# A change to a kernel

A Trainium2 kernel in raw Bass. Each change is traced through the code before it is run; then its result is given, and at the end why.

## The inputs

From the reference program:

~~~python
kernel_name = 'mk_seq_preln_d1_jaxref_r4_0dbe1c'
_drawn_inputs = setup_inputs
def setup_inputs(seed: int=0):
    np.random.seed(seed)
    _w = jnp.asarray
    def _L0_attn_setup():
        import jax, jax.numpy as jnp
        import numpy as np
        import math
        D_MODEL = 256
        NUM_HEADS = 16
        HEAD = D_MODEL // NUM_HEADS
        EPS = 1e-05
        def _layernorm(x, w, b):
            mean = jnp.mean(x, axis=-1, keepdims=True)
            var = jnp.var(x, axis=-1, keepdims=True)
            return (x - mean) * w / jnp.sqrt(var + EPS) + b
        key = jax.random.key(seed)
        ks = jax.random.split(key, 5)
        x = jax.random.normal(ks[0], (2, 512, D_MODEL), dtype=jnp.float32)
        wq = jax.random.uniform(ks[1], (NUM_HEADS, D_MODEL, HEAD), dtype=jnp.float32) * 0.02
        wk = jax.random.uniform(ks[2], (NUM_HEADS, D_MODEL, HEAD), dtype=jnp.float32) * 0.02
        wv = jax.random.uniform(ks[3], (NUM_HEADS, D_MODEL, HEAD), dtype=jnp.float32) * 0.02
        wo = jax.random.uniform(ks[4], (D_MODEL, D_MODEL), dtype=jnp.float32) * 0.02
        ln_w = jnp.ones((D_MODEL,), dtype=jnp.float32)
        ln_b = jnp.zeros((D_MODEL,), dtype=jnp.float32)
        return {'x': x, 'ln_w': ln_w, 'ln_b': ln_b, 'wq': wq, 'wk': wk, 'wv': wv, 'wo': wo}
    _L0_attn_in = _L0_attn_setup()
    def _L0_ffn_setup():
        import jax, jax.numpy as jnp
        import numpy as np
        B, T, E, C, H, G = (2, 512, 8, 256, 512, 16)
        key = jax.random.key(seed)
        ks = jax.random.split(key, 7)
        return {'hidden_states': jax.random.normal(ks[0], (B, T, C), jnp.float32), 'w_red': jax.random.normal(ks[1], (C, G), jnp.float32) * 0.02, 'wg': jax.random.normal(ks[2], (E, G), jnp.float32), 'W1': jax.random.normal(ks[3], (E, C, H), jnp.float32) * 0.02, 'b1': jax.random.normal(ks[4], (E, H), jnp.float32) * 0.02, 'W2': jax.random.normal(ks[5], (E, H, C), jnp.float32) * 0.02, 'b2': jax.random.normal(ks[6], (E, C), jnp.float32) * 0.02}
    _L0_ffn_in = _L0_ffn_setup()
    _d = {'L0_attn_x': _L0_attn_in['x'], 'L0_attn_ln_w': _L0_attn_in['ln_w'], 'L0_attn_ln_b': _L0_attn_in['ln_b'], 'L0_attn_wq': _L0_attn_in['wq'], 'L0_attn_wk': _L0_attn_in['wk'], 'L0_attn_wv': _L0_attn_in['wv'], 'L0_attn_wo': _L0_attn_in['wo'], 'L0_ffn_w_red': _L0_ffn_in['w_red'], 'L0_ffn_wg': _L0_ffn_in['wg'], 'L0_ffn_W1': _L0_ffn_in['W1'], 'L0_ffn_b1': _L0_ffn_in['b1'], 'L0_ffn_W2': _L0_ffn_in['W2'], 'L0_ffn_b2': _L0_ffn_in['b2']}
    _x0 = _d['L0_attn_x']
    _d['L0_attn_x'] = jax.random.normal(jax.random.fold_in(jax.random.key(seed), 1), (8, 1024, 256), dtype=_x0.dtype)
    del _x0
    return _d
def setup_inputs(seed=0):
    import zlib
    import numpy as np
    out = dict(_drawn_inputs(seed))
    spreads = {'L0_attn_ln_w': (1.0, 0.6), 'L0_attn_ln_b': (0.0, 0.404)}
    factors = {'L0_attn_wq': 8.0,
     'L0_attn_wk': 8.0,
     'L0_attn_wv': 8.0,
     'L0_attn_wo': 8.0,
     'L0_ffn_w_red': 7.83,
     'L0_ffn_wg': 7.818,
     'L0_ffn_W1': 7.767,
     'L0_ffn_b1': 64.0,
     'L0_ffn_W2': 7.547,
     'L0_ffn_b2': 200.0}
    for name, (base, spread) in spreads.items():
        noise = np.random.default_rng([zlib.crc32(name.encode()), seed]).standard_normal(out[name].shape)
        drawn = base * np.exp(spread * noise) if base else spread * noise
        out[name] = jnp.asarray(drawn.astype(out[name].dtype))
    for name, factor in factors.items():
        out[name] = (out[name] * factor).astype(out[name].dtype)
    return out
~~~

## The kernel

This version passes the check below. Parts that the changes do not touch are left out, as marked.

~~~python
from contextlib import ExitStack
import concourse.bass as bass
from concourse import mybir
P = 128
F32 = mybir.dt.float32
BF16 = mybir.dt.bfloat16
I32 = mybir.dt.int32
U32 = mybir.dt.uint32
ALU = mybir.AluOpType
ACT = mybir.ActivationFunctionType
X = mybir.AxisListType.X
B, S, D = 8, 1024, 256
H, HD = 16, 16
NTOK = B * S
DK = D // P
E, FF, RED = 8, 512, 16
FK = FF // P
EPS = 1e-5
CH = 512
CT = CH // P
NCH = NTOK // CH
PARTS = 3
GH = 4
GROUPS = B * H // GH
PAIRS = GROUPS // 2
ST = S // P
VW = 32
# ... lines 28 to 32 left out
REGION = NTOK + P
ROWW = D + 4
TILES = NTOK // P + E - 1
# ... lines 36 to 39 left out
def wait(eng, sem, value):
    if isinstance(value, int) and value <= 0:
        return
    eng.wait_ge(sem, value)
def wait_alone(eng, sem, value, passed):
    wait(eng, sem, value)
    if not isinstance(value, int):
        eng.sem_inc(passed, 1)
def load_stack(eng, stacks, group, blocks=range(6)):
    qparts, kparts, qst, kst, stack_in = stacks
    pair, h0 = group // 2, (group % 2) * GH * HD
    slot = group % STACKS
    heads = slice(h0, h0 + GH * HD)
    row = 0
    for part, times in Q_ROWS:
        for k in range(times):
# ... lines 56 to 58 left out
            eng.dma_start(qst[row:row + HD, slot].rearrange("e a h n -> e a (h n)"),
                          qparts[part, pair, group % 2].rearrange("a (e h) n -> e a (h n)", e=HD)
                          ).then_inc(stack_in[slot], 16)
            eng.dma_start(kst[row:row + HD, slot].rearrange("e h n -> e (h n)"),
                          kparts[k, pair, heads].rearrange("(e h) n -> e (h n)", e=HD)).then_inc(stack_in[slot], 16)
            row += HD
# ... lines 65 to 109 stand in the diff
            return ctx.enter_context(nc.sbuf_tensor(name, shape, dt))
        def sem(name):
            return ctx.enter_context(nc.semaphore(name))
        psum = ctx.enter_context(nc.psum_tensor("psum", [P, 8, 512], F32))
        c = dict(
            ident=sb("ident", [P, P]), identb=sb("identb", [P, P], BF16),
            mask=sb("mask", [P, P], BF16), below=sb("below", [P, P], BF16), ones=sb("ones", [P, P], BF16),
            lnw=sb("lnw", [P, DK]), lnb=sb("lnb", [P, DK]), minus_half=sb("minus_half", [P, CT]),
            counts=sb("counts", [P, E]), wr=sb("wr", [P, DK, E]), wo=sb("wo_sb", [P, DK, D]),
        )
        qst = sb("qst", [P, STACKS, 2, GH, CH], BF16)
        kst = sb("kst", [P, STACKS, GH, S], BF16)
# ... lines 122 to 130 stand in the diff
            mparts=sb("mparts", [P, 2, 4, GH * CT], BF16), mrest=sb("mrest", [P, 2, GH * CT]),
            mT=sb("mT", [PARTS * GH * CT, 2, P], BF16), causal=sb("causal", [P, S], BF16),
            masked_row=sb("masked_row", [P, 2, S], BF16), v_in=[sem(f"v_in{g}") for g in range(2)],
            causal_set=sem("causal_set"), v_columns_set=sem("v_columns_set"), pad_set=sem("pad_set"))
# ... lines 135 to 142 stand in the diff
        w2 = sb("w2_sb", [P, E * FK * D])
        b1s = sb("b1s", [P, E * FK])
        b2s = sb("b2s", [P, E * D])
        tile_row = sb("tile_row", [1, TILES], I32)
# ... lines 147 to 164 stand in the diff
            first[0](sp)
            second[0](sp)
            third[0](sp)
# ... lines 168 to 192 left out
def projections(nc, sem, psum, c, link, early, wo_in, x, ln_w, ln_b, wq, wk, wv, wo, w_red, wg,
                stacks, vrows, xz_dram):
    qparts, kparts, qst, kst, stack_in = stacks
    with ExitStack() as ctx:
        def sb(name, shape, dt=F32):
            return ctx.enter_context(nc.sbuf_tensor(name, shape, dt))
        ident, identb, mask, below, ones = c["ident"], c["identb"], c["mask"], c["below"], c["ones"]
# ... lines 200 to 226 left out
        router_in, router_dve, router_other = sem("router_in"), link["router_dve"], sem("router_other")
# ... lines 228 to 232 left out
        xz_out = link["xz_out"]
        turned, yT_ready = sem("turned"), sem("yT_ready")
        qk_ready, v_ready = sem("qk_ready"), sem("v_ready")
        part1, rest_ready, part2, part3 = sem("part1"), link["rest_ready"], sem("part2"), sem("part3")
# ... lines 237 to 239 left out
        def sync(sp):
# ... lines 241 to 244 left out
            def residual(i, u, load=True):
                wait(sp, xz_ready, lin(i, u, 2, 1, 1))
                sp.dma_start(xz_dram[lin(i, u, 2, 1)].rearrange("p (t d) -> p t d", d=D), xz[:, u]
                             ).then_inc(xz_out[u], 16)
                if load:
                    load_x(i + 1, u)
            def store(i, u, m):
                wait(sp, part3, lin(i, u, 2, 4, m + 1))
                pair = bass.ds(i + (m % 2) * B, 1)
                if m < 2:
                    for group in range(2):
                        dst = qparts[:, pair, group, u].rearrange("a o p n -> p (o a) n")
                        sp.dma_start(dst, parts[group * GH * HD:(group + 1) * GH * HD, u, m]).then_inc(parts_out[u], 16)
                else:
                    dst = kparts[:, pair, :, u * CH:(u + 1) * CH]
                    sp.dma_start(dst.rearrange("a o p n -> p (o a) n"), parts[:, u, m]).then_inc(parts_out[u], 16)
# ... lines 261 to 347 left out
        def vector(dve):
# ... lines 349 to 387 left out
            def normalised(i, u):
                wait(dve, rstd1_ready, lin(i, u, 2, 1, 1))
                wait(dve, yn_ready, lin(i, u, 2, 1, -1))
                for t in range(CT):
                    last = dve.tensor_scalar(z[:, u, t], xt[:, u, t], mv[:, u, t, 0:1], rstd1[:, u, t:t + 1],
                                             ALU.subtract, ALU.mult)
                last.then_inc(z_ready, 1)
            def residual(i, u):
# ... lines 396 to 431 left out
        def scalar(act):
# ... lines 433 to 453 left out
            def split(i, u, after=None, beyond=None):
# ... lines 455 to 457 left out
                def second(m):
                    wait(act, rest_ready, lin(i, u, 2, 4, m + 1))
                    act.activation(parts[:, u, m, 1], rest[:, m], ACT.Copy).then_inc(part2, 1)
# ... lines 461 to 494 left out
        def tensor(pe):
            pe.wait_ge(consts_set, 9)
            def turn_router():
                pe.wait_ge(router_dve, 4)
                pe.wait_ge(yT_ready, NCH)
# ... lines 500 to 548 left out
UNITS = [(0, j) for j in range(4)] + [(1, j) for j in range(8)]
NU = len(UNITS)
ITEMS = [(0, 0, 4), (1, 0, 4)] + [(i, h, 2) for i in (2, 3) for h in (0, 2)] + [
    (i, h, 1) for i in range(4, 8) for h in range(4)]
NI = len(ITEMS)
STACKS = 3
# ... lines 555 to 562 stand in the diff
PATTERN = ("FSFSSSFSWSFSSWFSSSFWSFSWFSSSFWSFSSFWSSFSWSFSSFSSFWSFSSSFWFSS"
           "SFWSFSSFSWFSSSW")
STREAM = [(0, 0, 1), (0, 1, 1), "m1", (0, 2, 1), (0, 3, 1), (1, 0, 1), (1, 1, 1), (1, 2, 1), (1, 3, 1), (2, 0,
          2), (2, 2, 1), (2, 3, 1), (3, 0, 4), (4, 0, 1), (4, 1, 1), (4, 2, 1), (4, 3, 1), (5, 0, 1), (5, 1,
          1), (5, 2, 1), (5, 3, 1), (6, 0, 1), (6, 1, 1), (6, 2, 1), (6, 3, 1), (7, 0, 1), (7, 1, 1), "m0",
          (7, 2, 1), (7, 3, 1), (8, 0, 1), (8, 1, 1), (8, 2, 1), (8, 3, 1), (9, 0, 1), (9, 1, 1), (9, 2, 1),
          (9, 3, 1), (10, 0, 2), (10, 2, 2), (11, 0, 4)]
# ... lines 570 to 576 stand in the diff
def whose(entry, group):
    return group + OWNER.get(entry, 0)
def number_steps():
    number = {}
    for group in range(-1, GROUPS):
        for entry in STREAM:
# ... lines 583 to 589 left out
def attention(nc, sem, psum, c, link, early, stacks, vrows, feed, tail, route, experts, resident, experts_in, wo_in):
    qparts, kparts, qst, kst, stack_in = stacks
    with ExitStack() as ctx:
        def sb(name, shape, dt=F32):
            return ctx.enter_context(nc.sbuf_tensor(name, shape, dt))
        identb, mask = c["identb"], c["mask"]
        vraw, vst, mneg, mparts, mrest, mT, causal, masked_row, v_in, causal_set, v_columns_set, pad_set = (
# ... lines 597 to 609 stand in the diff
                load_values(sp, early, vrows, group)
            def load_max(group, half):
# ... lines 612 to 622 stand in the diff
            for group in range(GROUPS):
# ... lines 624 to 630 stand in the diff
                if group + 2 < GROUPS:
# ... lines 632 to 652 stand in the diff
                wait(pool, pv_done, STRIPS * NU * (group - 1))
                wait(pool, v_in[group % 2], 16 * (group // 2 + 1))
                pool.tensor_copy(vst[:, group % 2].rearrange("p t (h w) -> p (t h) w", w=VW)[:, :, 0:HD],
                                 vraw[:, group % 2].rearrange("p t (h d) -> p (t h) d", d=HD)).then_inc(v_placed, 1)
# ... lines 657 to 668 left out
            def hide(group, n):
                wait(pool, step_taken, NUMBER[group, LAST_STEP[n]] + 1)
                part = pT[:, n % 3, :, 0:P]
                pool.affine_select(out=part, in_=part, compare_op=ALU.is_ge, fill=0.0, base=0,
                                   pattern=[[0, GH], [1, P]], channel_multiplier=-1).then_inc(masked, 1)
# ... lines 674 to 681 left out
            for group in range(GROUPS):
# ... lines 683 to 685 left out
                for kind in PATTERN:
                    if kind == "S":
                        entry = next(steps)
                        if entry in OWNER or entry != LAST_STEP[entry[0]]:
                            continue
# ... lines 691 to 706 stand in the diff
                act.dma_start(w2[:, e * FK * D:(e + 1) * FK * D].rearrange("p (k f) -> p k f", k=FK),
                              W2[e].rearrange("(k p) f -> p k f", p=P)).then_inc(experts_in, 16)
            def turned_max(group, half):
                number = NUMBER[group, "m%d" % half]
                wait(act, step_ready, STRIPS * (number + 1))
                wait(act, m_in[half], 16 * group)
                act.activation(mT[:, half], psum[0:PARTS * GH * CT, 4 + number % SB, 0:P], ACT.Copy
                               ).then_inc(step_taken, 1)
            def exponential(group, entry):
# ... lines 716 to 718 left out
                if h0 == 0:
                    wait(act, pv_done, STRIPS * (NU * group + n - 2))
                wait(act, step_ready, STRIPS * (number + 1))
                act.activation(pT[:, n % 3, h0:h0 + nh, 0:cols],
                               psum[:, 4 + number % SB, 0:nh * cols].rearrange("p (h n) -> p h n", h=nh), ACT.Exp,
                               scale=HD ** -0.5).then_inc(step_taken, 1)
            (W1, b1, W2, b2), (w1, b1s, w2, b2s) = experts, resident
            def load_biases():
                act.dma_start(b1s[:, :], b1.rearrange("e (k p) -> p (e k)", p=P), allow_slow_non_contiguous=True
                              ).then_inc(experts_in, 16)
                act.dma_start(b2s[:, :], b2.rearrange("(o e) f -> o (e f)", o=1).broadcast_to([P, E * D])
                              ).then_inc(experts_in, 16)
# ... lines 731 to 733 left out
            act.wait_ge(link["router_dve"], 10)
            for u in range(2):
                act.wait_ge(link["xz_out"][u], 16 * (NCH // 2))
                act.wait_ge(link["parts_out"][u], 96 * (NCH // 2))
                act.wait_ge(link["v_out"][u], 32 * (NCH // 2))
            unit = -LAG
            for group in range(GROUPS):
                steps = iter(STREAM)
                for kind in PATTERN:
                    if kind == "S":
                        entry = next(steps)
# ... lines 745 to 759 left out
        def vector(dve):
            def largest(fill):
# ... lines 762 to 767 left out
                if tile < MASKED_FROM:
                    wait(dve, filled, STRIPS * parts_upto(fill + 1))
                    src = flat[:, 0:n * cols].rearrange("p (h n) -> p h n", h=n) if tile < 2 else src[:, :, 0:cols]
                    dve.tensor_reduce(dst, src, X, ALU.max, negate=True).then_inc(drained, 1)
                else:
                    for a in range(n):
                        at0 = a * cols if tile < 2 else a * 512
                        wait(dve, filled, STRIPS * (parts_upto(fill) + (a + 1 if tile > 1 else n)))
                        dve.tensor_tensor_reduce(masked_row[:, buf, a * cols:(a + 1) * cols], flat[:, at0:at0 + cols],
                                                 causal[:, S - cols:S], -1.0, 3e38, ALU.add, ALU.min, dst[:, a:a + 1]
                                                 ).then_inc(drained, 1)
            dve.wait_ge(causal_set, 2)
# ... lines 780 to 790 stand in the diff
                tile, h0, n = ITEMS[k]
                slot = group % STACKS
                if fill % NI == 0:
                    wait(pe, stack_in[slot], 192 * (group // STACKS + 1))
# ... lines 795 to 816 left out
            def turn_max(group, half):
                number = NUMBER[group, "m%d" % half]
                wait(pe, m_split, 2 * group + half + 1)
                wait(pe, step_taken, number + 1 - SB)
                flat = mparts[:, half].rearrange("p a m -> p (a m)")
                for c0 in range(0, 4 * GH * CT, STRIP):
                    pe.matmul(psum[c0:c0 + STRIP, 4 + number % SB, 0:P], flat[:, c0:c0 + STRIP], identb[:, :],
                              start=True, stop=True).then_inc(step_ready, STRIPS * STRIP // (4 * GH * CT))
            def scores(group, entry):
                n, h0, nh = entry
                number = NUMBER[group, entry]
                slot = group % STACKS
# ... lines 829 to 832 left out
                wait(pe, step_taken, number + 1 - SB)
# ... lines 834 to 842 left out
            def weigh(unit):
# ... lines 844 to 848 left out
                if j == 0:
                    wait(pe, oT_ready, 2 * group + half)
                if j >= 4 * half:
                    wait(pe, masked, 8 * group + j + 1)
                else:
                    wait(pe, step_taken, NUMBER[group, LAST_STEP[n]] + 1)
                for h in range(GH):
                    pe.matmul(psum[32 * h:32 * h + 32, 7, CH - cols:CH], vst[:, group % 2, j, h * VW:(h + 1) * VW],
                              pT[:, n % 3, h, 0:cols], start=(j == 0), stop=(j == 4 * half + 3),
                              skip_group_check=True).then_inc(pv_done, 1)
            pe.wait_ge(pad_set, 1)
            pe.wait_ge(link["rest_ready"], 4 * NCH)
            for fill in range(LEAD):
                fill_buffer(fill)
                if fill == EARLY:
                    pe.wait_ge(link["v_copied"], 2 * NCH)
                    pe.wait_ge(link["router_dve"], 10)
# ... lines 866 to 868 left out
            pe.wait_ge(link["ones_set"], 1)
            fill, unit = LEAD, -LAG
            for group in range(GROUPS):
                steps = iter(STREAM)
                for kind in PATTERN:
                    if kind == "S":
                        entry = next(steps)
# ... lines 876 to 887 left out
            for unit in range(NU * GROUPS - LAG, NU * GROUPS):
                weigh(unit)
# ... lines 890 to 896 stand in the diff
    order, token, nobody, start, grid, ones8, jgrid, tables_set = (
        route[k] for k in ("order", "token", "nobody", "start", "grid", "ones8", "jgrid", "tables_set"))
    pool.iota(counts[:, :], pattern=[[REGION, E]], base=0, channel_multiplier=0,
              allow_small_or_imprecise_dtypes=True).then_inc(tables_set, 1)
    pool.iota(start[:, :], pattern=[[REGION, E]], base=0, channel_multiplier=0,
# ... lines 902 to 908 left out
    pool.iota(jgrid[:, :, :], pattern=[[1, TILES], [0, E]], base=0, channel_multiplier=0,
              allow_small_or_imprecise_dtypes=True).then_inc(tables_set, 1)
    pool.memset(ones8[:, :], 1.0).then_inc(tables_set, 1)
# ... lines 912 to 930 stand in the diff
def routing(nc, sem, psum, c, link, feed, tail, route, dealt, tile_row, tile_expert):
    with ExitStack() as ctx:
        def sb(name, shape, dt=F32):
            return ctx.enter_context(nc.sbuf_tensor(name, shape, dt))
        ident, below, ones, counts = c["ident"], c["below"], c["ones"], c["counts"]
        RU = 4
        rows = sb("rows", [P, RU, CT, ROWW])
# ... lines 938 to 949 left out
        slot = sb("slot", [P, RU, CT], I32)
# ... lines 951 to 953 left out
        upto = sb("upto", [1, E])
        behind = sb("behind", [1, TILES, E])
# ... lines 956 to 963 stand in the diff
            sem("stats_ready2"), sem("var_ready2"), sem("rstd_ready2"), sem("ve_ready2"))
        h_turned, hT_ready = sem("h_turned"), sem("hT_ready")
# ... lines 966 to 968 left out
        sent = link["sent"]
        ends_ready, nobody_out, pads_out = sem("ends_ready"), sem("nobody_out"), sem("pads_out")
        def over_chunks(one):
            for n in range(NCH + 2):
                one(n)
        def absent(n):
            return not 0 <= n < NCH
        def pad(eng, e):
# ... lines 977 to 993 stand in the diff
            for e in range(E // 2):
                pad(sp, e)
            sp.wait_ge(nobody_out, 16)
            sp.wait_ge(pads_out, 16 * E)
        def gpsimd(pool):
            def deviation(n):
# ... lines 1000 to 1003 left out
                pool.tensor_scalar(ve[:, n % 2], mv[:, n % 2, :, 1], EPS, None, ALU.add).then_inc(ve_ready, 1)
# ... lines 1005 to 1007 left out
            def deal(n):
# ... lines 1009 to 1011 left out
                for t in range(CT):
                    pool.indirect_dma_start(
                        out=dealt[:, :],
                        out_offset=bass.IndirectOffsetOnAxis(ap=slot[:, n % RU, t:t + 1].bitcast(U32), axis=0),
# ... lines 1016 to 1021 stand in the diff
            def turn_h(n):
                if absent(n):
# ... lines 1024 to 1026 left out
                act.activation(hT[:, n % 2], psum[:, 4:6], ACT.Copy).then_inc(hT_ready, 1)
# ... lines 1028 to 1043 left out
        def tensor(pe):
            def turn_h(n):
                if absent(n):
                    return
                wait(pe, route["x1_ready"], n + 1)
# ... lines 1049 to 1079 left out
            def one(n):
                if n == 1:
                    pe.wait_ge(link["step_taken"], len(NUMBER))
# ... lines 1083 to 1092 stand in the diff
        def vector(dve):
            def summed(n):
                if absent(n):
                    return
                own = rows[:, n % RU]
                wait(dve, wo_ready, n + 1)
                wait(dve, feed["xz_in"][n % RESIDUALS], 16 * (n // RESIDUALS + 1))
                wait(dve, sent[n % RU], 16 * CT * (n // RU))
                dve.tensor_tensor(own[:, :, 0:D], psum[:, 2 * (n % 2):2 * (n % 2) + 2].rearrange("p b (t d) -> p (b t) d", d=D), feed["xz"][:, n % RESIDUALS],
                                  ALU.add).then_inc(x1_ready, 1)
            def statistics(n):
                if absent(n):
                    return
                own = rows[:, n % RU]
                wait(dve, x1_ready, n + 1)
# ... lines 1108 to 1115 left out
            BEFORE, STEPS = 3, 7
            def stepwise(n, taken):
                def then(ins):
                    nonlocal taken
                    taken += 1
                    ins.then_inc(step, 1)
                    wait(dve, step, STEPS * n + taken)
                return then
            def choose(n):
# ... lines 1125 to 1127 left out
                then = stepwise(n, 0)
# ... lines 1129 to 1140 left out
            def deal_out(n):
                if absent(n):
                    return
                then = stepwise(n, BEFORE)
                own = rows[:, n % RU]
# ... lines 1146 to 1150 left out
                then(dve.tensor_tensor(place[:, :, :], psum[:, 7, 0:CT * E].rearrange("p (t e) -> p t e", e=E),
                                       counts[:, :].rearrange("p (o e) -> p o e", o=1).broadcast_to([P, CT, E]),
                                       ALU.add))
                dve.tensor_scalar(token[:, :], token[:, :], float(CH), None, ALU.add)
                then(dve.tensor_tensor(first[:, :, :], place[:, :, :], chosen[:, :, :], ALU.mult))
                dve.tensor_tensor(counts[:, :], psum[:, 7, CT * E:CT * E + E], counts[:, :], ALU.add)
                then(dve.tensor_reduce(best[:, :], first[:, :, :], X, ALU.add))
# ... lines 1158 to 1170 stand in the diff
                nonlocal done
                done += 1
                ins.then_inc(step, 1)
                dve.wait_ge(step, done)
            dve.wait_ge(slot_ready, NCH)
# ... lines 1176 to 1180 left out
            then(dve.tensor_tensor_scan(upto[:, :], ones8[:, :], ntiles[:, :], 0.0, ALU.mult, ALU.add))
            def each(a):
                return a.rearrange("p (o e) -> p o e", o=1).broadcast_to([1, TILES, E])
            then(dve.tensor_tensor(behind[:, :, :], each(upto[:, :]), jgrid[:, :, :], ALU.is_le))
            then(dve.tensor_reduce(ej[:, :], behind[:, :, :], X, ALU.add))
            then(dve.tensor_tensor(behind[:, :, :], behind[:, :, :], each(ntiles[:, :]), ALU.mult))
# ... lines 1187 to 1198 stand in the diff
            return ctx.enter_context(nc.sbuf_tensor(name, shape, dt))
        TU = 8
        rows = sb("rows_m", [P, TU, ROWW])
        hn = sb("hn_m", [P, 2, D])
        hT = sb("hT_m", [P, 2, DK, P])
        w1t = early["vst"].rearrange("p g t n -> p g (t n)")
        warm = early["mrest"][:, 0, 0:1]
# ... lines 1206 to 1212 stand in the diff
        up_ready, pre_ready, gelu_ready = sem("up_ready"), sem("pre_ready"), sem("gelu_ready")
        down_ready, w1_ready = sem("down_ready"), sem("w1_ready")
        o1_ready, orow_ready = sem("o1_ready"), sem("orow_ready")
        sent = [sem(f"sent_m{u}") for u in range(TU)]
        def over_tiles(eng, tile):
# ... lines 1218 to 1221 left out
        def entry(eng, table, i, u, most):
            return eng.value_load(table[0:1, bass.ds(lin(i, u, TU, 1), 1)], min_val=0, max_val=most)
        def sync(sp):
            def tile(i, u):
                wait(sp, orow_ready, lin(i, u, TU, 1, 1 - TU))
                row = entry(sp, tile_row, i, u, E * REGION)
                sp.dma_start(rows[:, u], dealt[bass.ds(row, P), :]).then_inc(row_in[u], 16)
            sp.wait_ge(link["tiles_set"], 2)
            for dealt_chunks in link["sent"]:
                sp.wait_ge(dealt_chunks, 16 * CT * NCH // 4)
            over_tiles(sp, tile)
        def gpsimd(pool):
            passed = sem("pool_passed4")
            def tile(i, u):
                wait_alone(pool, orow_ready, lin(i, u, TU, 1, 1), passed)
                pool.indirect_dma_start(
                    out=out, out_offset=bass.IndirectOffsetOnAxis(ap=token[:, u].bitcast(U32), axis=0),
                    in_=orow[:, u], in_offset=None, bounds_check=NTOK - 1, oob_is_err=False).then_inc(sent[u], 16)
            over_tiles(pool, tile)
            for u in range(TU):
                pool.wait_ge(sent[u], 16 * len(range(u, TILES, TU)))
        def vector(dve):
            dve.wait_ge(experts_in, WEIGHTS)
            dve.wait_ge(link["tiles_set"], 2)
            def normed(i, u):
# ... lines 1247 to 1249 left out
                wait(dve, row_in[u4], lin(i + u // TU, 0, 1, 16, 16))
                wait(dve, h_turned, n - 1)
                dve.tensor_scalar(hn[:, u % 2], rows[:, u4, 0:D], rows[:, u4, D + 2:D + 3], rows[:, u4, D + 3:D + 4],
                                  ALU.subtract, ALU.mult).then_inc(h_ready, 1)
# ... lines 1254 to 1264 left out
            def tile(i, u):
# ... lines 1266 to 1275 left out
                dve.scalar_tensor_tensor(out=orow[:, u], in0=o1[:, u % 2], scalar=rows[:, u, D:D + 1], in1=rows[:, u, 0:D],
                                         op0=ALU.mult, op1=ALU.add).then_inc(orow_ready, 1)
# ... lines 1278 to 1281 left out
        def scalar(act):
            def turned_h(i, u):
                if beyond(i, u):
                    return
                wait(act, h_turned, lin(i, u, TU, 1, 1))
                act.activation(hT[:, u % 2], psum[:, u % 2, 0:DK * P].rearrange("p (k n) -> p k n", k=DK), ACT.Copy
                               ).then_inc(hT_ready, 1)
            def fetch(i, u):
# ... lines 1290 to 1292 left out
                wait(act, up_ready, lin(i, u, TU, 1, -1))
                act.activation(w1t[:, u % 2], w1[:, bass.ds(e * (DK * FF), DK * FF)], ACT.Copy).then_inc(w1_ready, 1)
            def gelu(i, u):
                if beyond(i, u):
                    return
                wait(act, pre_ready, lin(i, u, TU, 1, 1))
                wait(act, down_ready, lin(i, u, TU, 1, -1))
# ... lines 1300 to 1304 left out
            act.wait_ge(experts_in, WEIGHTS)
            act.activation(warm, b1s[:, 0:1], ACT.Gelu)
            act.wait_ge(link["tiles_set"], 2)
# ... lines 1308 to 1357 left out
def kernel(**inputs):
# ... lines 1359 to 1363 left out
    for name in _INS:
# ... lines 1365 to 1372 left out
        args.append(nc.dram_tensor(name + "_in", a.shape, mybir.dt.from_np(a.dtype), kind="ExternalInput").ap())
    args.append(nc.dram_tensor("out", (NTOK, D), F32, kind="ExternalOutput").ap())
# ... lines 1375 to 1377 left out
~~~

## The check

Each version is built for the chip and then run in the instruction-level simulator with its race detector on. The run must end, and the outputs must be finite and agree with the reference within bounds. A version can fail by a data race, a semaphore race, a deadlock, NaN or inf, wrong values, a read of memory that it has not written, or a refusal by the build. The simulator fills memory that was never written with NaN and refuses most reads of bytes that still belong to an earlier tile. The race detector takes semaphore waits and drains, with what follows from them, as order. Queue order serves between TensorE's matmuls and transposes, except in the row-tile case below; on another engine it does not order a compute instruction's write after an earlier compute instruction's read, whatever the distance. It also counts as data races, when nothing orders them, two engines on one PSUM bank and 32-partition quadrant, reads included; two matmuls from different row tiles of one tiling mode into one bank and quadrant; and two Pool instructions in which different Q7 cores both read or both write the same 16 partitions, the cores being counted from each operand's start partition. A wait on an engine's compute instruction covers its earlier compute instructions. Most reads of SBUF or PSUM bytes last written under another tensor's name are refused, padding included.

## Change 1, to the kernel above

~~~diff
--- before.py
+++ after.py
@@ -65,45 +65,60 @@
 def load_values(eng, early, vrows, group):
     src = vrows[group // 2, :, (group % 2) * GH * HD:(group % 2 + 1) * GH * HD]
     eng.dma_start(early["vraw"][:, group % 2], src.rearrange("(t p) n -> p t n", p=P)).then_inc(early["v_in"][group % 2], 16)
-def feed_views(feed, n):
-    slot, part = (GROUPS + n % FEEDS // 2) % STACKS, n % 2
-    views = []
-    for stack in (feed["kst"][:, slot].rearrange("p h n -> p (h n)"),
-                  feed["qst"][:, slot].rearrange("p a h n -> p (a h n)")):
-        views.append(stack.bitcast(F32)[:, part * DK * CH:(part + 1) * DK * CH].rearrange("p (k n) -> p k n", k=DK))
-    return views
+def feed_view(feed, n):
+    slot, part = (GROUPS + n // 4) % STACKS, n % 4
+    stack = (feed["kst"][:, slot].rearrange("p h n -> p (h n)") if part < 2 else
+             feed["qst"][:, slot].rearrange("p a h n -> p (a h n)"))
+    return stack.bitcast(F32)[:, part % 2 * DK * CH:(part % 2 + 1) * DK * CH].rearrange("p (k n) -> p k n", k=DK)
 def load_attention(eng, feed, n):
-    at, rs = feed_views(feed, n)
-    tokens = slice(n % 2 * CH, (n % 2 + 1) * CH)
-    for k in range(DK):
-        heads = feed["attn"][n // 2 + k * B].rearrange("(h w) n -> h w n", w=VW)
-        eng.dma_start(at[:, k], heads[:, 0:HD, tokens]).then_inc(feed["at_in"][n % FEEDS], 16)
-        inverse = feed["inverse"][n // 2 + k * B, :, tokens].rearrange("h (x n) -> h x n", x=1)
-        eng.dma_start(rs[:, k], inverse.broadcast_to([H // 2, HD, CH])).then_inc(feed["at_in"][n % FEEDS], 16)
+    heads = feed["attn"][n].rearrange("(h w) k n -> h w (k n)", w=VW)
+    eng.dma_start(feed_view(feed, n), heads[:, 0:HD]).then_inc(feed["at_in"][n % FEEDS], 16)
 def load_residual(eng, feed, n):
     eng.dma_start(feed["xz"][:, n % RESIDUALS], feed["residual"][n].rearrange("p (t d) -> p t d", d=D)
                   ).then_inc(feed["xz_in"][n % RESIDUALS], 16)
-def load_sums(eng, tail, pair):
+def store_sums(eng, tail, group, half):
+    wait(eng, tail["oT_ready"], 2 * group + half + 1)
+    eng.dma_start(tail["sum_rows"][group, half], tail["oT"][HD:P:VW, (2 * group + half) % RING]
+                  ).then_inc(tail["sums_out"], 16)
+def load_sums(eng, tail, group):
+    wait(eng, tail["sums_out"], 32 * (group + 1))
+    wait(eng, tail["rsum_ready"], group - 1)
+    eng.dma_start(tail["sums"][:, group % 2], tail["sum_rows"][group].rearrange("a h (b n) -> (a h b) n", n=SUMS)
+                  ).then_inc(tail["sums_in"], 16)
+def inverted(eng, tail, group):
+    wait(eng, tail["sums_in"], 16 * (group + 1))
+    wait(eng, tail["rsum_out"], 16 * (group - 1))
+    eng.reciprocal(tail["rsum"][:, group % 2], tail["sums"][:, group % 2]).then_inc(tail["rsum_ready"], 1)
+def store_inverted(eng, tail, group):
+    wait(eng, tail["rsum_ready"], group + 1)
+    eng.dma_start(tail["inverse"][group].rearrange("a h (b n) -> (a h b) n", n=SUMS), tail["rsum"][:, group % 2]
+                  ).then_inc(tail["rsum_out"], 16)
+def load_inverted(eng, tail, group):
+    wait(eng, tail["rsum_out"], 16 * (group + 1))
+    wait(eng, tail["normal"], 2 * group)
     for half in range(2):
-        wait(eng, tail["oT_out"][half], 32 * (pair + 1))
-    wait(eng, tail["rsum_ready"], pair - 1)
-    heads = tail["attn"][pair].rearrange("(h w) (b n) -> h w b n", w=VW, n=GH * HD)
-    eng.dma_start(tail["sums"][:, pair % 2], heads[:, HD]).then_inc(tail["sums_in"], 16)
-def inverted(eng, tail, pair):
-    wait(eng, tail["sums_in"], 16 * (pair + 1))
-    wait(eng, tail["rsum_out"], 16 * (pair - 1))
-    eng.reciprocal(tail["rsum"][:, pair % 2], tail["sums"][:, pair % 2]).then_inc(tail["rsum_ready"], 1)
-def store_inverted(eng, tail, pair):
-    wait(eng, tail["rsum_ready"], pair + 1)
-    eng.dma_start(tail["inverse"][pair].rearrange("h (b n) -> (h b) n", n=GH * HD), tail["rsum"][:, pair % 2]
-                  ).then_inc(tail["rsum_out"], 16)
+        inverse = tail["inverse"][group, half].rearrange("h (x n) -> h x n", x=1)
+        eng.dma_start(tail["spread"][:, half], inverse.broadcast_to([GH, VW, CH])
+                      ).then_inc(tail["spread_in"], 16)
+def normalised(eng, tail, group):
+    wait(eng, tail["spread_in"], 32 * (group + 1))
+    for half in range(2):
+        own = tail["oT"][:, (2 * group + half) % RING]
+        eng.tensor_tensor(own, own, tail["spread"][:, half], ALU.mult).then_inc(tail["normal"], 1)
+def store_attention(eng, tail, group):
+    pair, rows = group // 2, slice(group % 2 * GH * VW, (group % 2 + 1) * GH * VW)
+    for half in range(2):
+        wait(eng, tail["normal"], 2 * group + half + 1)
+        eng.dma_start(tail["attn"][2 * (pair % B) + half, rows, pair // B], tail["oT"][:, (2 * group + half) % RING]
+                      ).then_inc(tail["oT_out"][(2 * group + half) % RING], 16)
 def build(nc, x, ln_w, ln_b, wq, wk, wv, wo, w_red, wg, W1, b1, W2, b2, out):
     qparts = nc.dram_tensor("qparts", (PARTS, PAIRS, 2, 2, HD * GH, CH), BF16, kind="Internal").ap()
     kparts = nc.dram_tensor("kparts", (PARTS, PAIRS, P, S), BF16, kind="Internal").ap()
     vrows = nc.dram_tensor("vrows", (PAIRS, S, H // 2 * HD), F32, kind="Internal").ap()
     xz_dram = nc.dram_tensor("xz_dram", (NCH, P, CT * D), F32, kind="Internal").ap()
-    attn_dram = nc.dram_tensor("attn_dram", (PAIRS, H // 2 * VW, S), F32, kind="Internal").ap()
-    rsum_dram = nc.dram_tensor("rsum_dram", (PAIRS, H // 2, S), F32, kind="Internal").ap()
+    attn_dram = nc.dram_tensor("attn_dram", (NCH, H // 2 * VW, DK, CH), F32, kind="Internal").ap()
+    sums_dram = nc.dram_tensor("sums_dram", (GROUPS, 2, GH, CH), F32, kind="Internal").ap()
+    rsum_dram = nc.dram_tensor("rsum_dram", (GROUPS, 2, GH, CH), F32, kind="Internal").ap()
     dealt = nc.dram_tensor("dealt", (E * REGION + P, ROWW), F32, kind="Internal").ap()
     with ExitStack() as ctx:
         def sb(name, shape, dt=F32):
@@ -122,9 +137,11 @@
         stack_in = [sem(f"stack_in{g}") for g in range(STACKS)]
         wo_in = sem("wo_in")
         feed = dict(at_in=[sem(f"at_in{u}") for u in range(FEEDS)], xz_in=[sem(f"xz_in{u}") for u in range(RESIDUALS)],
-                    attn=attn_dram, inverse=rsum_dram, residual=xz_dram, qst=qst, kst=kst)
-        tail = dict(oT_out=[sem(f"oT_out{half}") for half in range(2)], sums_in=sem("sums_in"),
-                    rsum_ready=sem("rsum_ready"), rsum_out=sem("rsum_out"), attn=attn_dram, inverse=rsum_dram)
+                    attn=attn_dram, residual=xz_dram, qst=qst, kst=kst)
+        tail = dict(oT_out=[sem(f"oT_out{u}") for u in range(RING)], sums_out=sem("sums_out"), sums_in=sem("sums_in"),
+                    rsum_ready=sem("rsum_ready"), rsum_out=sem("rsum_out"), spread_in=sem("spread_in"),
+                    normal=sem("normal"), attn=attn_dram, sum_rows=sums_dram,
+                    inverse=rsum_dram)
         stacks = qparts, kparts, qst, kst, stack_in
         early = dict(
             vraw=sb("vraw", [P, 2, ST, GH * HD]), vst=sb("vst", [P, 2, ST, GH * VW]), mneg=sb("mneg", [P, 2, 2, GH * CT]),
@@ -135,8 +152,10 @@
         link = dict(
             ones_set=sem("ones_set"), rest_ready=sem("rest_ready"), v_copied=sem("v_copied"), router_dve=sem("router_dve"),
             parts_out=[sem(f"parts_out{u}") for u in range(2)], v_out=[sem(f"v_out{u}") for u in range(2)],
-            xz_out=[sem(f"xz_out{u}") for u in range(2)], step_taken=sem("step_taken"), oT_ready=sem("oT_ready"),
+            xz_out=[sem(f"xz_out{u}") for u in range(2)], step_taken=sem("step_taken"), pv_done=sem("pv_done"),
+            oT_ready=sem("oT_ready"),
             sent=[sem(f"sent{u}") for u in range(4)], tiles_set=sem("tiles_set"))
+        tail["oT_ready"] = link["oT_ready"]
         first = projections(nc, sem, psum, c, link, early, wo_in, x, ln_w, ln_b, wq, wk, wv, wo, w_red, wg,
                             stacks, vrows, xz_dram)
         w1 = sb("w1_sb", [P, E * DK * FF])
@@ -147,18 +166,19 @@
         tile_expert = sb("tile_expert", [1, TILES], I32)
         experts_in = sem("experts_in")
         feed["xz"] = sb("xz_r", [P, RESIDUALS, CT, D])
-        tail["oT"] = sb("oT", [P, 2, CH])
-        tail["sums"] = sb("sums", [P, 2, GH * HD])
-        tail["rsum"] = sb("rsum", [P, 2, GH * HD])
-        route = dict(aT=sb("aT", [P, 2, DK, CH]), order=sb("order", [P, CT, E]), token=sb("token", [P, CT]),
+        tail["oT"] = sb("oT", [P, RING, CH])
+        tail["spread"] = sb("spread", [P, 2, CH])
+        tail["sums"] = sb("sums", [P, 2, SUMS])
+        tail["rsum"] = sb("rsum", [P, 2, SUMS])
+        route = dict(order=sb("order", [P, CT, E]), token=sb("token", [P, CT]),
                      nobody=sb("nobody", [P, ROWW]), start=sb("start", [1, E]), grid=sb("grid", [1, E, NTOK // P]),
                      ones8=sb("ones8", [1, E]), jgrid=sb("jgrid", [1, TILES, E]), tables_set=sem("tables_set"),
-                     aT_ready=sem("aT_ready"), wo_ready=sem("wo_ready"), x1_ready=sem("x1_ready"))
+                     wo_ready=sem("wo_ready"), x1_ready=sem("x1_ready"))
         second = attention(nc, sem, psum, c, link, early, stacks, vrows, feed, tail, route, (W1, b1, W2, b2),
                            (w1, b1s, w2, b2s), experts_in, wo_in)
         third = routing(nc, sem, psum, c, link, feed, tail, route, dealt, tile_row, tile_expert)
         fourth = mlp(nc, sem, psum, link, early, c["ident"], experts_in, w1, w2, b1s, b2s, tile_row, tile_expert,
-                     route["aT"], dealt, out)
+                     tail["oT"], dealt, out)
         block = ctx.enter_context(nc.Block())
         @block.sync
         def _(sp):
@@ -555,8 +575,9 @@
 SB = 3
 STRIPS = P // STRIP
 MASKED_FROM = 0
-FEEDS, RESIDUALS = 6, 4
-EAGER, INVERT_LAST = 4, 2
+FEEDS, RESIDUALS = 12, 4
+RING, SUMS = 5, CH * GH * 2 // P
+INVERT_LAST, NORMAL_LAST = 2, 5
 AHEAD = 2
 def columns(c, j):
     return CH - max(0, j - 4 * c) * P
@@ -570,7 +591,7 @@
 OWNER = {"m0": 1, "m1": 0}
 ITEM_ORDER = [0, 21, 3, 13, 14, 1, 15, 10, 11, 2, 4, 5, 8, 19, 12, 17, 20, 16, 9, 7, 18, 6]
 LEAD, LAG = 22, 2
-PLACE, INVERT, EARLY = 3, 2, 15
+PLACE, INVERT, EARLY, NORMAL = 3, 15, 15, 2
 HEADS_OF = [ITEMS[k][2] if ITEMS[k][0] >= MASKED_FROM else 1 for k in ITEM_ORDER]
 def parts_upto(fill):
     return fill // NI * sum(HEADS_OF) + sum(HEADS_OF[:fill % NI])
@@ -597,13 +618,13 @@
             early[k] for k in ("vraw", "vst", "mneg", "mparts", "mrest", "mT", "causal", "masked_row", "v_in", "causal_set",
                                "v_columns_set", "pad_set"))
         pT = sb("pT", [P, 3, GH, CH])
-        oT, oT_out, attn_dram = tail["oT"], tail["oT_out"], tail["attn"]
+        oT, oT_out = tail["oT"], tail["oT_out"]
         v_placed = sem("v_placed")
         m_in = [sem(f"m_in{half}") for half in range(2)]
         filled, drained = sem("filled"), sem("drained")
         m_chain, m_split = sem("m_chain"), sem("m_split")
         step_ready, step_taken = sem("step_ready"), link["step_taken"]
-        masked, pv_done, oT_ready = sem("masked"), sem("pv_done"), link["oT_ready"]
+        masked, pv_done, oT_ready = sem("masked"), link["pv_done"], link["oT_ready"]
         def sync(sp):
             def load_v(group):
                 wait(sp, v_placed, group - 1)
@@ -612,11 +633,6 @@
                 wait(sp, step_taken, NUMBER[group, "m%d" % half] + 1)
                 dst = qst[KROWS:MROWS, group % STACKS, half]
                 sp.dma_start(dst.rearrange("a h (t n) -> a (h t) n", n=P), mT[:, half]).then_inc(m_in[half], 16)
-            def store(group, half):
-                wait(sp, oT_ready, 2 * group + half + 1)
-                rows = slice(group % 2 * GH * VW, (group % 2 + 1) * GH * VW)
-                sp.dma_start(attn_dram[group // 2, rows, half * CH:(half + 1) * CH], oT[:, half]
-                             ).then_inc(oT_out[half], 16)
             for half in range(2):
                 if OWNER["m%d" % half]:
                     load_max(0, half)
@@ -624,7 +640,7 @@
                 if not OWNER["m1"]:
                     load_max(group, 1)
                 if group:
-                    store(group - 1, 1)
+                    store_sums(sp, tail, group - 1, 1)
                 if group + 1 < GROUPS:
                     wait(sp, pv_done, STRIPS * NU * group)
                     load_v(group + 1)
@@ -632,21 +648,25 @@
                     load_stack(sp, stacks, group + 2)
                 else:
                     sp.wait_ge(pv_done, STRIPS * NU * group)
-                    sp.wait_ge(tail["rsum_out"], 16 * (B + 2))
-                    for n in range(EAGER):
-                        if n // 2 == group - (GROUPS - 2):
-                            load_attention(sp, feed, n)
+                    for u in range(RING):
+                        sp.wait_ge(tail["oT_out"][u], 16 * len(range(u, 4 * (B + 4), RING)))
+                    for n in range(4):
+                        load_attention(sp, feed, 4 * (group + 2 - GROUPS) + n)
+                        if group + 2 == GROUPS:
                             load_residual(sp, feed, n)
-                if group % 2 == 0 and group:
-                    load_sums(sp, tail, group // 2 - 1)
-                if group % 2 and group > 1:
-                    store_inverted(sp, tail, group // 2 - 1)
-                store(group, 0)
+                if group:
+                    load_sums(sp, tail, group - 1)
+                store_sums(sp, tail, group, 0)
+                if group > 1:
+                    store_attention(sp, tail, group - 2)
                 if group + 1 < GROUPS:
                     for half in range(2):
                         if OWNER["m%d" % half]:
                             load_max(group + 1, half)
-            store(GROUPS - 1, 1)
+                if group:
+                    store_inverted(sp, tail, group - 1)
+                    load_inverted(sp, tail, group - 1)
+            store_sums(sp, tail, GROUPS - 1, 1)
         def gpsimd(pool):
             pool.wait_ge(v_columns_set, 2)
             def place(group):
@@ -691,16 +711,20 @@
                         half, j = UNITS[entry[0]]
                         if j >= 4 * half:
                             hide(group, entry[0])
+                        if entry[0] == NORMAL and group > 1:
+                            normalised(pool, tail, group - 2)
                         if entry[0] == PLACE and group + 1 < GROUPS:
                             place(group + 1)
                     elif kind == "F":
                         after_fill(fill)
                         fill += 1
+            normalised(pool, tail, GROUPS - 2)
         def scalar(act):
             def evacuate(group, half):
                 wait(act, pv_done, STRIPS * (NU * group + (4, NU)[half]))
-                wait(act, oT_out[half], 16 * group)
-                act.activation(oT[:, half], psum[:, 7], ACT.Copy).then_inc(oT_ready, 1)
+                m = 2 * group + half
+                wait(act, oT_out[m % RING], 16 * (m // RING))
+                act.activation(oT[:, m % RING], psum[:, 7], ACT.Copy).then_inc(oT_ready, 1)
             def load_expert(e):
                 act.dma_start(w1[:, e * DK * FF:(e + 1) * DK * FF].rearrange("p (k f) -> p k f", k=DK),
                               W1[e].rearrange("(k p) f -> p k f", p=P)).then_inc(experts_in, 16)
@@ -780,11 +804,9 @@
             for fill in range(NI * GROUPS):
                 largest(fill)
                 group, k = divmod(fill - LEAD, NI)
-                if group > 1 and group % 2 and k == INVERT:
-                    inverted(dve, tail, group // 2 - 1)
-            inverted(dve, tail, PAIRS - 2)
-            for n in range(AHEAD):
-                weighted(dve, feed, route, n)
+                if group > 0 and k == INVERT:
+                    inverted(dve, tail, group - 1)
+            inverted(dve, tail, GROUPS - 2)
         def tensor(pe):
             def fill_buffer(fill):
                 group, k, buf = fill // NI, ITEM_ORDER[fill % NI], fill % 2
@@ -890,7 +912,7 @@
             pe.wait_ge(drained, NI * GROUPS)
             pe.wait_ge(wo_in, 16)
             for n in range(AHEAD):
-                times_wo(pe, psum, c, route, n)
+                times_wo(pe, psum, c, feed, route, n)
         return sync, gpsimd, vector, scalar, tensor
 def routing_tables(pool, c, route):
     counts = c["counts"]
@@ -912,19 +934,15 @@
     pool.memset(nobody[:, :], 0.0).then_inc(tables_set, 1)
     pool.wait_ge(tables_set, 8)
     pool.memset(nobody[:, D + 1:D + 2], float(NOWHERE)).then_inc(tables_set, 1)
-def weighted(dve, feed, route, n):
-    wait(dve, feed["at_in"][n % FEEDS], 64 * (n // FEEDS + 1))
-    at, rs = feed_views(feed, n)
-    wait(dve, route["wo_ready"], n - 1)
-    dve.tensor_tensor(route["aT"][:, n % 2], at, rs, ALU.mult).then_inc(route["aT_ready"], 1)
-def times_wo(pe, psum, c, route, n, tiles=(0, 1, 2, 3)):
+def times_wo(pe, psum, c, feed, route, n, tiles=(0, 1, 2, 3)):
+    at = feed_view(feed, n)
     if tiles[0] == 0:
-        wait(pe, route["aT_ready"], n + 1)
+        wait(pe, feed["at_in"][n % FEEDS], 16 * (n // FEEDS + 1))
         wait(pe, route["x1_ready"], n - 1)
     for t in tiles:
         for k in range(DK):
             mm = pe.matmul(psum[:, 2 * (n % 2) + t // 2, (t % 2) * D:(t % 2 + 1) * D],
-                           route["aT"][:, n % 2, k, t * P:(t + 1) * P], c["wo"][:, k],
+                           at[:, k, t * P:(t + 1) * P], c["wo"][:, k],
                            start=(k == 0), stop=(k == DK - 1))
     if tiles[-1] == CT - 1:
         mm.then_inc(route["wo_ready"], 1)
@@ -956,8 +974,7 @@
         ej = sb("ej", [1, TILES])
         cj = sb("cj", [1, TILES])
         rj = sb("rj", [1, TILES])
-        rk = sb("rk", [1, TILES])
-        aT_ready, wo_ready, x1_ready = route["aT_ready"], route["wo_ready"], route["x1_ready"]
+        wo_ready, x1_ready = route["wo_ready"], route["x1_ready"]
         order, token, nobody, start, grid, ones8, jgrid, tables_set = (
             route[k] for k in ("order", "token", "nobody", "start", "grid", "ones8", "jgrid", "tables_set"))
         stats_ready, var_ready, rstd_ready, ve_ready = (
@@ -977,17 +994,25 @@
             row = eng.value_load(ends[0:1, e:e + 1], min_val=0, max_val=E * REGION)
             eng.dma_start(dealt[bass.ds(row, P), :], nobody[:, :]).then_inc(pads_out, 16)
         def sync(sp):
-            for n in range(EAGER, NCH):
-                wait(sp, aT_ready, n + 1 - FEEDS)
-                if n == EAGER + 3:
-                    store_inverted(sp, tail, PAIRS - 1)
-                if n // 2 == B - 1:
-                    sp.wait_ge(tail["rsum_out"], 16 * PAIRS)
-                load_attention(sp, feed, n)
+            load_sums(sp, tail, GROUPS - 1)
+            store_attention(sp, tail, GROUPS - 2)
+            for n in range(RESIDUALS, NCH):
                 wait(sp, x1_ready, n + 1 - RESIDUALS)
                 load_residual(sp, feed, n)
-                if n == EAGER + 1:
-                    load_sums(sp, tail, PAIRS - 1)
+                ahead = n + 4
+                if ahead == 8:
+                    sp.wait_ge(link["pv_done"], STRIPS * NU * GROUPS)
+                if ahead == NCH - 2:
+                    for u in range(RING):
+                        sp.wait_ge(tail["oT_out"][u], 16 * len(range(u, 2 * GROUPS, RING)))
+                if ahead < NCH:
+                    wait(sp, wo_ready, ahead + 1 - FEEDS)
+                    load_attention(sp, feed, ahead)
+                if n == RESIDUALS + INVERT_LAST:
+                    store_inverted(sp, tail, GROUPS - 1)
+                    load_inverted(sp, tail, GROUPS - 1)
+                if n == RESIDUALS + NORMAL_LAST:
+                    store_attention(sp, tail, GROUPS - 1)
             sp.wait_ge(tables_set, 9)
             sp.dma_start(dealt[E * REGION:E * REGION + P, :], nobody[:, :]).then_inc(nobody_out, 16)
             sp.wait_ge(ends_ready, 1)
@@ -1016,6 +1041,8 @@
                         in_=rows[:, n % RU, t], in_offset=None).then_inc(sent[n % RU], 16)
             def one(n):
                 deviation(n - 1)
+                if n == NORMAL_LAST:
+                    normalised(pool, tail, GROUPS - 1)
                 deal(n - 2)
             over_chunks(one)
         def scalar(act):
@@ -1083,10 +1110,10 @@
                     pe.wait_ge(link["oT_ready"], 2 * GROUPS)
                 ahead = n < AHEAD or absent(n)
                 if not ahead:
-                    times_wo(pe, psum, c, route, n, (0, 1))
+                    times_wo(pe, psum, c, feed, route, n, (0, 1))
                 turn_h(n - 1)
                 if not ahead:
-                    times_wo(pe, psum, c, route, n, (2, 3))
+                    times_wo(pe, psum, c, feed, route, n, (2, 3))
                 rank(n - 2)
                 logits(n - 1)
             over_chunks(one)
@@ -1158,13 +1185,11 @@
                 dve.tensor_copy(slot[:, n % RU], best[:, :]).then_inc(slot_ready, 1)
             def one(n):
                 choose(n - 2)
-                if n + 1 >= AHEAD and not absent(n + 1):
-                    weighted(dve, feed, route, n + 1)
                 statistics(n - 1)
                 summed(n)
                 deal_out(n - 2)
                 if n == INVERT_LAST:
-                    inverted(dve, tail, PAIRS - 1)
+                    inverted(dve, tail, GROUPS - 1)
             over_chunks(one)
             done = STEPS * NCH
             def then(ins):
@@ -1187,12 +1212,12 @@
             then(dve.tensor_reduce(cj[:, :], behind[:, :, :], X, ALU.add))
             then(dve.tensor_tensor(rj[:, :], jgrid[:, :, 0], cj[:, :], ALU.subtract))
             then(dve.tensor_scalar(rj[:, :], rj[:, :], float(P), None, ALU.mult))
-            then(dve.tensor_scalar(rk[:, :], ej[:, :], float(REGION), None, ALU.mult))
-            then(dve.tensor_tensor(rj[:, :], rj[:, :], rk[:, :], ALU.add))
+            then(dve.tensor_scalar(cj[:, :], ej[:, :], float(REGION), None, ALU.mult))
+            then(dve.tensor_tensor(rj[:, :], rj[:, :], cj[:, :], ALU.add))
             dve.tensor_scalar(tile_row[:, :], rj[:, :], float(E * REGION), None, ALU.min).then_inc(link["tiles_set"], 1)
             dve.tensor_scalar(tile_expert[:, :], ej[:, :], float(E - 1), None, ALU.min).then_inc(link["tiles_set"], 1)
         return sync, gpsimd, vector, scalar, tensor
-def mlp(nc, sem, psum, link, early, ident, experts_in, w1, w2, b1s, b2s, tile_row, tile_expert, weighted_rows, dealt,
+def mlp(nc, sem, psum, link, early, ident, experts_in, w1, w2, b1s, b2s, tile_row, tile_expert, attention_rows, dealt,
         out):
     with ExitStack() as ctx:
         def sb(name, shape, dt=F32):
@@ -1206,7 +1231,7 @@
         pre = sb("pre", [P, 2, FK, P])
         gT = sb("gT", [P, 2, FK, P])
         o1 = sb("o1", [P, 2, D])
-        orow = weighted_rows.rearrange("p a k n -> p (a k n)").rearrange("p (u d) -> p u d", d=D)
+        orow = attention_rows[:, 0:TU * D // CH].rearrange("p a n -> p (a n)").rearrange("p (u d) -> p u d", d=D)
         token = sb("token_m", [P, TU, 1], I32)
         row_in = [sem(f"row_in{u}") for u in range(TU)]
         h_ready, h_turned, hT_ready = sem("h_ready3"), sem("h_turned3"), sem("hT_ready3")
~~~

### Trace

1. The hunks, in order.
 - `feed_views` becomes `feed_view`: one view in `kst`/`qst`. `load_attention` becomes one DMA on `at_in`. New helpers: `store_sums`, `load_inverted`, `normalised`, `store_attention`.
 - DRAM: `attn_dram` becomes (NCH, 256, DK, CH); `sums_dram` is new; `rsum_dram` becomes per group.
 - `tail`/`link`: per-slot `oT_out` (RING of them), `sums_out`, `spread_in`, `normal`, shared `pv_done`.
 - SBUF: `oT` goes from 2 to 5 slots, `spread` is new, `sums`/`rsum` are smaller, `aT` is gone; `mlp` takes `oT` for `orow`.
 - Constants: FEEDS 12, RING 5, SUMS 32, INVERT 15, NORMAL 2, NORMAL_LAST 5.
 - Attention: new SP order, Pool `normalised`, `evacuate` over the ring, DVE `inverted` per group, `weighted` removed.
 - Routing: new SP loop, `rk` replaced by `cj`, `times_wo` reads `feed_view`.

2. Shapes. NCH = 8192/512 = 16 and GROUPS = 32. SUMS = 512·4·2/128 = 32, so `sum_rows[group]` [2,4,512] becomes (2·4·16 = 128, 32) and matches `sums[:, g%2]`. `oT[HD:P:VW, slot]` names partitions 16, 48, 80, 112, which are the four sum rows, into [4,512]; the partition step sits in dim 0, on a DMA. `spread[:, half]` receives [4,32,512], 128 partitions in (h w) order. `heads[:, 0:HD]` is [8,16,1024] into [128,2,512], in the same element order. These agree.

3. Do feed views overlap live data? Slot = (32 + n//4) % 3: n 0–3 use slot 2, 4–7 slot 0, 8–11 slot 1, 12–15 slot 2. A `kst` slot is 4096 bf16 = 2048 fp32, two parts of 1024; `qst` is the same. At iteration 30 SP waits `pv_done` for 30 groups, so group 29 (slot 2) is finished; at 31 group 30 (slot 0) is. `ahead == 8` waits for all 32 groups, freeing slot 1. Loads 12 and up wait `wo_ready` for `ahead + 1 - FEEDS`: load 12 waits for 1, so chunk 0's matmuls have read those bytes. Closed by those waits.

4. The sum chain for group g. ACT writes `oT` and `oT_ready` rises; `store_sums` waits 2g+half+1. `load_sums` waits 32(g+1), every store issued so far. `inverted` waits 16(g+1); `store_inverted` waits g+1; `load_inverted` waits 16(g+1) and `normal` 2g, so the prior group has left `spread`. `normalised` waits 32(g+1), which follows `store_sums`' reads. `rsum` slot g%2 is rewritten after `rsum_out` 16(g−1). `sums` slot g%2 is reloaded after `rsum_ready` ≥ g−1, meaning group g−2 was inverted. No later increment can stand in for an earlier one, since SP waits out each link.

5. Can it deadlock? Pool at group g, unit 2, needs `load_inverted(g-2)`, issued at the end of SP iteration g−1. That needs `inverted(g-2)` from DVE at group g−1, k 15, which needs `load_sums(g-2)` earlier in that same SP iteration. `evacuate(g,1)` needs `store_attention(g-2)`, in SP iteration g after `normalised(g-2)`. At the end: `inverted(30)` follows the fills; `inverted(31)` comes at DVE n=2; `load_inverted(31)` at SP n=6 after `x1_ready` 3; Pool waits at n=5, having dealt chunks 0–2, so x1 can reach 6 for SP n=9, because `summed(5)` needs only `sent[1]` from `deal(1)`. The chain advances.

6. Ring reuse. m = 2g+half, slot m%5; `evacuate` waits `16 * (m // RING)`, so it follows store m−5 on its slot. Each slot has at most one store in flight, so partial counts do not mix.

7. DRAM ordering of `attn_dram`. Chunk n = 2b+half holds pairs b and b+8. Chunks 0–7 need pairs up to 11, groups up to 23, m < 48. SP waits `range(u, 4*(B+4), RING)`, 48 stores. Closed for these.

8. Chunks 8–13 load in routing with no `oT_out` wait; the next one stands at `ahead == NCH - 2`, that is 14. Chunk 13 has b=6, half 1: pairs 6 and 14, groups 28, 29, so m = 57 and 59 for the later pair. Is each store known complete? SP waits `oT_ready` 64 in `store_sums(31,1)`, so all 64 `evacuate` calls are past. Evacuate 60 waited store 55, 61 waited 56, 62 waited 57, 63 waited 58. This covers chunks 8 to 12 (chunk 12 needs 56 and 58) and m = 57.

9. Store m = 59 is slot 4, twelfth use. Its next tenant would be m = 64, which does not exist; `evacuate(29,1)` itself waited only 16·11. Which wait reaches `oT_out[4]` = 192 before load 13? At n=9 SP waits `x1_ready` 6, then `wo_ready` 14−12 = 2, then issues `load_attention(sp, feed, 13)`. Only n=10 waits `len(range(4, 64, 5))` = 12 uses. `sums_out`, `rsum_out`, `spread_in` belong to other DMAs.

10. Does the shared SP queue order them? `store_attention(29)` is issued in iteration 31, long before. The Trainium skill's DMA page says two DMAs through the same engine are not ordered, and a later completion does not show that an earlier write landed; only the completion semaphore does. So the write of `attn[13]`, rows 128–255, k=1, and its read by load 13 stay unordered on every schedule.

11. Remaining places. `mlp` reuses `oT[:, 0:4]`, 2048 fp32 = 8·256. The last `store_attention` reads are awaited at n=10, and chunk 14 then leads on to PE and DVE. `cj` is rewritten after `then` waited for its reader. Pool's `tensor_tensor` has SBUF operands only. PE's fp32 operand comes straight after `at_in`. SBUF grows little: −8 KiB `aT`, +6 KiB `oT`, +4 KiB `spread`.

12. Weighing: the only fault found is the missing order between store m=59 and the load of chunk 13. In practice the store lands much earlier, so values would be right, but the race detector counts waits. A data race on DRAM is forecast, with doubt only over how the detector treats one queue's DMAs.

Verdict before the run: it fails with a data race (chance of passing: 33 in 100).

### Result

The version passed the check.

## Why change 1 passed

A near version failed with a semaphore race:

~~~text
SemaphoreRace: SP (I-386) waits for semaphore $125 sums_out >= 32, which can be met by SP (I-361) (incremented it to 16), SP (I-367) (incremented it to 32) and also by SP (I-367) (incremented it to 32), SP (I-384) (incremented it to 48): on hardware the wait may pass after either.
~~~

From that version to this one:

~~~diff
--- before.py
+++ after.py
@@ -655,7 +655,7 @@
                         if group + 2 == GROUPS:
                             load_residual(sp, feed, n)
-                store_sums(sp, tail, group, 0)
                 if group:
                     load_sums(sp, tail, group - 1)
+                store_sums(sp, tail, group, 0)
                 if group > 1:
                     store_attention(sp, tail, group - 2)
@@ -807,4 +807,5 @@
                 if group > 0 and k == INVERT:
                     inverted(dve, tail, group - 1)
+            inverted(dve, tail, GROUPS - 2)
         def tensor(pe):
             def fill_buffer(fill):
~~~

The place closest to failure is the counting on `sums_out`. Every `store_sums` raises the one semaphore by 16, and `load_sums` waits for `32 * (group + 1)`. That wait is sound only if every further store's increment is ordered after the wait or after the increments it counts.

In iteration 1 SP now runs `store_sums(sp, tail, group - 1, 1)`, then `load_sums(sp, tail, group - 1)`, then `store_sums(sp, tail, group, 0)`. Only two stores, reaching 16 and 32, stand before the wait for 32, so it proves both landed. The same holds for every later group: 2g stores precede a wait for 32g.

The near version issued `store_sums(sp, tail, group, 0)` before that `load_sums`. Its message names the wait `>= 32` and the increments to 16, 32 and 48 (I-361, I-367, I-384): the third store could stand in for an earlier one. The deciding rule comes from the message, and the Trainium skill's DMA page agrees: DMAs in flight sharing one semaphore can fill its count early.

The other added line, `inverted(dve, tail, GROUPS - 2)`, is no part of this race. The loop over the fills ends in group 30, so it inverts only up to group 29; without the line `store_inverted` for group 30 would wait for `rsum_ready` without end.

Chunk 13's load is likely accepted through `wait(eng, tail["rsum_out"], 16 * (group + 1))` in `load_inverted` for group 30. That wait is met by `store_inverted`, which SP issued after `store_attention` of group 29.

The trace in hindsight. The forecast was wrong in steps 9 and 10, and step 12 rests on them. Step 9 recounted correctly that no `oT_out` wait reaches store 59 before chunk 13's load, but dismissed the rest: "`sums_out`, `rsum_out`, `spread_in` belong to other DMAs". Step 10 then judged the checker by the DMA page.

In iteration 31 `store_attention(sp, tail, group - 2)` precedes `store_inverted(sp, tail, group - 1)`, and `load_inverted` waits for the latter's `rsum_out`. Tracing the waits after store 59 would have shown this cover, which is the likely reason for the pass.

The page grants less for the chip: each increment follows only the earlier writes of its own SDMA engine, so completion is not FIFO per issuing engine, and its rule is to wait on the first DMA's own semaphore. By that rule the wait that step 10 missed is still missing in the passing version; whether these two DMAs could come apart was not run on a chip.

Step 4 closed the `sums_out` chain rightly with "every store issued so far", but did not name the issue order as what keeps it.

To carry over. When several DMAs raise one shared semaphore, check at each wait that the increment of every DMA beyond the counted ones is ordered after the wait or after the counted increments. When forecasting the check, trace which later waits on the same engine cover an earlier DMA, and keep that apart from what the DMA page grants on the chip.
